# A change to a kernel

A Trainium2 kernel in Tile. Each change is traced through the code before it is run; then its result is given, and at the end why.

## The inputs

From the reference program:

~~~python
kernel_name = 'mk_conv_attn_hybrid_d2_conv_nchw256_1e4387'
~~~

The reference program's inputs, by name, type and shape:

~~~text
x: float32 [4, 256, 64, 64]
L0_conv_w_off: float32 [27, 256, 3, 3]
L0_conv_b_off: float32 [27]
L0_conv_w_conv: float32 [256, 256, 3, 3]
L1_attn_gamma: float32 [256]
L1_attn_beta: float32 [256]
L1_attn_Wq: float32 [256, 256]
L1_attn_Wk: float32 [256, 256]
L1_attn_Wv: float32 [256, 256]
L1_attn_Wg: float32 [256, 256]
L1_attn_bg: float32 [256]
L1_attn_Wo: float32 [256, 256]
L1_attn_bo: float32 [256]
L1_ffn_router_w: float32 [8, 256]
L1_ffn_w1: float32 [8, 256, 256]
L1_ffn_b1: float32 [8, 256]
L1_ffn_w2: float32 [8, 256, 256]
L1_ffn_b2: float32 [8, 256]
~~~

## The kernel

This version passes the check below. Parts that the changes do not touch are left out, as marked.

~~~python
import math
from contextlib import ExitStack
import concourse.bass as bass
import concourse.tile as tile
from concourse import mybir
from concourse.masks import make_identity
from concourse._compat import with_exitstack
F32 = mybir.dt.float32
I32 = mybir.dt.int32
AF = mybir.ActivationFunctionType
ALU = mybir.AluOpType
AX = mybir.AxisListType
PSUM = bass.MemoryType.PSUM
DRAM = bass.MemoryType.DRAM
P = 128
B, C, H, W = 4, 256, 64, 64
HW = H * W
NCH = C // P
K2 = 9
NR = HW // P
NOFF = 3 * K2
QUAD = 32
TH, TW = H + 2, W + 3
HEADS, DHEAD = 8, 32
NE = 8
CR = C + NE
BLK = 512
NT = BLK // P
RB = BLK // W
STEPS = NR * K2
NGB = 10
# ... lines 32 to 37 stand in the diff
EPS = 1e-5
HALVES = 2
HB = NBLK // HALVES
TOK = B * HB * BLK
TB = 256
NTB = TB // P
CAP = TOK + TB
NTILE = (2 * TOK + NE * (TB - 1)) // TB
# ... lines 46 to 49 left out
NG = B * NT
# ... lines 51 to 53 left out
def conv_attn_moe_kernel(
# ... lines 55 to 60 left out
    gamma: bass.AP,
    beta: bass.AP,
# ... lines 63 to 66 left out
    bg: bass.AP,
# ... lines 68 to 75 left out
):
    nc = tc.nc
    V, S, T, G = nc.vector, nc.scalar, nc.tensor, nc.gpsimd
# ... lines 79 to 93 left out
        )
        G.affine_select(
            out=mv, in_=mv, compare_op=ALU.is_ge, fill=0.0, base=size - 1,
            pattern=[[size, P // size], [0, size]], channel_multiplier=-1,
        )
        return m
    def per_channel(ap, name):
        t = const.tile([P, NCH], F32, name=name)
# ... lines 102 to 110 stand in the diff
        return t
    def routed(rows, rw, ps_turned, ps_out, pool, name):
        pr = ps_out.tile([P, len(rows), NE], F32, name=f"{name}_pr", tag="om")
        for n, w in enumerate(rows):
            tp = ps_turned.tile([P, C], F32, name=f"{name}_tp{n}", tag="tp")
            for ch in range(NCH):
                T.transpose(tp[:, ch * P : (ch + 1) * P], w[:, ch * P : (ch + 1) * P], ident)
            wT = pool.tile([P, C], F32, name=f"{name}_wT{n}", tag="sT")
            S.copy(wT, tp)
# ... lines 120 to 124 left out
        for n, w in enumerate(rows):
            V.tensor_copy(w[:, C:], pr[:, n, :])
    issued = []
    def in_turn(ins, others):
        for other in others:
            tc.add_manual_dep(
                ins.ins, other.ins.name,
                mybir.DependencyInfo(mybir.DependencyClass.NoSync, mybir.DependencyReason.DATA),
                reason="order of issue",
            )
    def rstd_of(pool, var, n, name, twice=False, into=None):
        ve = pool.tile([P, n], F32, name=f"{name}_ve", tag=f"ve{n}")
        if twice:
            V.tensor_scalar(ve, var, 1.0 + EPS, EPS * EPS, ALU.mult, ALU.add)
        else:
            V.tensor_scalar(ve, var, EPS, None, ALU.add)
# ... lines 141 to 143 left out
        issued.append(G.tensor_tensor(r, ve, nhalf[:, :n], ALU.pow))
        return r
    def layernorm(pool, dst, src, name, twice=False):
# ... lines 147 to 152 left out
        for i in range(NT):
            V.tensor_scalar(
                dst[:, i, :], src[:, i, :], mv[:, i, 0:1], r[:, i : i + 1],
                ALU.subtract, ALU.mult,
            )
    tables = [dram.tile([TH * TW, 2 * C], F32, name=f"table{b}") for b in range(B)]
    t1 = [
        [dram.tile([P, NT, CR], F32, name=f"t1_{b}_{j}") for j in range(NBLK)]
        for b in range(B)
    ]
    with ExitStack() as actx:
        aw = actx.enter_context(tc.tile_pool(name="a_w", bufs=1))
        ax = actx.enter_context(tc.tile_pool(name="a_x", bufs=2))
        apad = actx.enter_context(tc.tile_pool(name="a_pad", bufs=2))
        ap_ = actx.enter_context(tc.tile_pool(name="a_params", bufs=2))
        atmp = actx.enter_context(tc.tile_pool(name="a_tmp", bufs=1))
        ag = actx.enter_context(tc.tile_pool(name="a_gather", bufs=1))
        asm = actx.enter_context(tc.tile_pool(name="a_sm", bufs=5))
        ast = actx.enter_context(tc.tile_pool(name="a_stage", bufs=2))
        ps_tp = actx.enter_context(tc.tile_pool(name="ps_tp", bufs=4, space=PSUM))
        ps_om = actx.enter_context(tc.tile_pool(name="ps_om", bufs=2, space=PSUM))
        ps_acc = actx.enter_context(tc.tile_pool(name="ps_acc", bufs=2, space=PSUM))
        group_mean = block_diagonal(aw, "group_mean", GROUP, 1.0 / GROUP)
        xraw = {}
        def load_image(b):
            t = ax.tile([P, NCH, HW], F32, name=f"xraw{b}", tag="xraw")
            for ch in range(NCH):
                for h in range(2):
                    cols = slice(h * HW // 2, (h + 1) * HW // 2)
                    nc.sync.dma_start(
                        t[:, ch, cols],
                        x[b, ch * P : (ch + 1) * P].rearrange("p h w -> p (h w)")[:, cols],
                    )
            xraw[b] = t
        load_image(0)
        woff_sb = aw.tile([P, NCH, 3, 3, QUAD], F32, name="woff_sb")
        V.memset(woff_sb, 0.0)
        for ch in range(NCH):
            nc.sync.dma_start(
                woff_sb[:, ch, :, :, :NOFF],
                w_off[ch * P : (ch + 1) * P].rearrange("p (ki kj) o -> p ki kj o", kj=3),
            )
        boff_sb = aw.tile([3 * QUAD, 1], F32, name="boff_sb")
        V.memset(boff_sb, 0.0)
        nc.sync.dma_start(boff_sb[QUAD : QUAD + NOFF], b_off.unsqueeze(1))
        tap_sum = aw.tile([3 * QUAD, NOFF], F32, name="tap_sum")
# ... lines 199 to 221 stand in the diff
        for half in range(2):
            ps = slice(half * 64, half * 64 + 64)
            G.iota(gi[ps, 0], pattern=[[2, NR], [0, K2]], base=half - 1, channel_multiplier=0)
            G.iota(gi[ps, 1], pattern=[[0, NR], [0, K2]], base=-1, channel_multiplier=1)
        V.tensor_copy(grid, gi)
        ti = atmp.tile([P, 2, NR, K2], I32, name="ti", tag="ki32")
# ... lines 228 to 236 stand in the diff
            gm = asm.tile([P, NCH], F32, name=f"gm{b}", tag="gm", bufs=2)
            dv = asm.tile([P, NCH], F32, name=f"dv{b}", tag="dv", bufs=2)
            nb = asm.tile([P, NCH], F32, name=f"nb{b}", tag="nb", bufs=2)
            ve = asm.tile([P, NCH], F32, name=f"ve{b}", tag="gve", bufs=2)
            rs = asm.tile([P, NCH], F32, name=f"rs{b}", tag="grs", bufs=2)
            pm = []
            def stats(ch, j):
                V.bn_stats(st[:, ch, j, :], xr[:, ch, j * BLK : (j + 1) * BLK])
                if j == NBLK - 1:
                    V.bn_aggr(mv[:, ch, :], st[:, ch].rearrange("p j s -> p (j s)"))
            def group_of(src):
                pm.append(ps_om.tile([P, NCH], F32, name=f"pm{b}_{len(pm)}", tag="om"))
                T.matmul(pm[-1], group_mean, src, start=True, stop=True)
            def deviations():
                V.tensor_copy(gm, pm[0])
                V.tensor_tensor(dv, mv[:, :, 0], gm, ALU.subtract)
                V.tensor_tensor(dv, dv, dv, ALU.mult)
                V.tensor_tensor(dv, dv, mv[:, :, 1], ALU.add)
# ... lines 255 to 260 stand in the diff
                    n += 1
            out_.append((n + 1, lambda: group_of(mv[:, :, 0])))
            out_.append((n + 2, deviations))
            out_.append((n + 3, lambda: group_of(dv)))
            out_.append((n + 4, lambda: V.tensor_scalar(ve, pm[1], EPS, None, ALU.add)))
            out_.append(
                (n + 5, lambda: G.tensor_tensor(rs, ve, nhalf[:, :NCH], ALU.pow))
            )
            out_.append((n + 7, shift))
# ... lines 270 to 293 stand in the diff
                    for ch in range(NCH):
                        T.transpose(
                            t["tp"][:, ch * P : (ch + 1) * P], xc[:, ch, i * P : (i + 1) * P],
                            ident,
                        )
                def leave(i):
                    if i == 0:
                        t["zt"] = ast.tile([P, NT, C], F32, name=f"zt{b}_{q}", tag="zt")
                    zt = t["zt"]
                    S.copy(zt[:, i, :], t["tp"])
                    if i < NT - 1:
                        return
# ... lines 306 to 312 stand in the diff
                                zt[yl * W : (yl + 1) * W],
                            )
                def rows_of(n):
                    if n == 0:
                        t["po"] = ps_om.tile([3 * QUAD, RB, W], F32, name=f"po{b}_{q}", tag="om")
                    ch, ki = divmod(n, 3)
                    T.matmul(
                        t["po"], woff_sb[:, ch, ki].rearrange("p kj o -> p (kj o)"),
# ... lines 321 to 327 stand in the diff
                    of = slice(max(0, kj - 1), W - max(0, 1 - kj))
                    S.activation(
                        oc[ps, :, to], t["po"][ps, :, of], AF.Identity, bias=boff_sb[ps]
                    )
                def summed(half):
                    if half == 0:
                        t["pt"] = ps_om.tile([P, NT, NOFF], F32, name=f"pt{b}_{q}", tag="om")
                    ocf = oc.rearrange("p y x -> p (y x)")
                    for i in range(half * 2, half * 2 + 2):
                        T.matmul(
                            t["pt"][:, i, :], ocf[:, i * P : (i + 1) * P], tap_sum,
# ... lines 339 to 414 stand in the diff
        gs = [ag.tile([P, 4 * C], F32, name=f"g{i}") for i in range(NGB)]
        ss, tps, sTs, accs, outs, last_corner = {}, {}, {}, {}, {}, {}
        def split(n):
            b, m = divmod(n, STEPS)
            return b, *divmod(m, K2)
        def gather(n):
            b, r, k = split(n)
            g = G.indirect_dma_start(
                out=gs[n % NGB], out_offset=None, in_=tables[b],
                in_offset=bass.IndirectOffsetOnAxis(
                    ap=params[b][0][:, r, k : k + 1], axis=0
# ... lines 426 to 428 left out
            tc.declare_no_dep(g.ins, group=buffer, reason="ordered by the last corner")
            tc.add_to_no_dep_group(buffer, g.ins)
            return g
        def corner0(n):
            b, r, k = split(n)
            ss[n] = asm.tile([P, C], F32, name=f"s{n}", tag="s")
            first = S.activation(
                ss[n], gs[n % NGB][:, :C], AF.Copy, scale=params[b][1][:, 0, r, k : k + 1]
            )
            tc.add_to_no_dep_group(f"buffer {n % NGB}", first.ins)
        def corner(n, c):
            if 0 <= n < B * STEPS:
                b, r, k = split(n)
                last_corner[n] = V.scalar_tensor_tensor(
                    ss[n], gs[n % NGB][:, c * C : (c + 1) * C],
                    params[b][1][:, c, r, k : k + 1], ss[n], ALU.mult, ALU.add,
                )
        def corners(n):
            corner(n, 1)
            corner(n - 1, 3)
            corner(n, 2)
# ... lines 450 to 456 left out
        def to_sbuf(n):
            sTs[n] = asm.tile([P, C], F32, name=f"sT{n}", tag="sT")
            S.copy(sTs[n], tps.pop(n))
        def product(n):
            b, r, k = split(n)
            if k == 0:
                accs[n // K2] = ps_acc.tile([P, BLK], F32, name=f"acc{b}_{r}", tag="acc")
                for ch in range(NCH):
                    T.matmul(
                        accs[n // K2][:, ch * P : (ch + 1) * P],
# ... lines 467 to 469 left out
                for ch in range(NCH):
                    T.matmul(
                        accs[n // K2][:, C:CR], xraw[b][:, ch, r * P : (r + 1) * P],
# ... lines 473 to 475 left out
            for ch in range(NCH):
                T.matmul(
                    accs[n // K2][:, :CR], sT[:, ch * P : (ch + 1) * P], wconv_sb[:, ch, k, :],
                    start=False, stop=(k == K2 - 1 and ch == NCH - 1),
                )
        def done(tile_):
            b, r = divmod(tile_, NR)
            if r % NT == 0:
                outs[b] = ast.tile([P, NT, CR], F32, name=f"o{b}_{r}", tag="o")
# ... lines 485 to 491 stand in the diff
        )
        order = {nc.vector.engine, nc.scalar.engine, nc.tensor.engine, nc.gpsimd.engine}
        with tc.manual_schedule(engines=order):
            total = B * STEPS
            for n in range(NGB):
                gather(n)
            for n in range(3):
# ... lines 499 to 510 stand in the diff
                    corner0(n + 3)
                if n + 1 < total:
                    corners(n + 2)
                if n < total:
                    turned(n)
                    to_sbuf(n)
                if 0 < n <= total:
                    product(n - 1)
                if n > 1 and (n - 1) % K2 == 0:
                    done((n - 1) // K2 - 1)
                for fn in todo.pop(n, ()):
                    fn()
                if n % 2 == 0 and n + NGB < total:
                    g = gather(n + NGB)
                    tc.add_manual_dep(
                        g.ins, last_corner[n + 1].ins.name,
# ... lines 527 to 534 left out
    early_state = state_pool.tile([P, HB * B * STATE], F32, name="early_state")
    state = [
        [
            early_state[:, (j * B + b) * STATE : (j * B + b + 1) * STATE] if j < HB
            else state_pool.tile([P, STATE], F32, name=f"st{b}_{j}")
            for j in range(NBLK)
        ]
        for b in range(B)
    ]
    t2 = {
        (b, j): dram.tile([P, NT, C], F32, name=f"t2_{b}_{j}")
        for b in range(B) for j in range(HB)
# ... lines 547 to 551 left out
    def transpose_in(psum_pool, src, name):
        for ch in range(NCH):
            tp = psum_pool.tile([P, BLK], F32, name=f"{name}_{ch}", tag="tp")
# ... lines 555 to 560 left out
    att = att_pool.tile([P, NCH, B, B], F32, name="att")
# ... lines 562 to 570 left out
    wctx = ctx.enter_context(ExitStack())
    dw = wctx.enter_context(tc.tile_pool(name="d_w", bufs=1))
    wv_sb = load_weight(dw, wv, "wv_sb")
    wg_sb = load_weight(dw, wg, "wg_sb")
    rw_sb = load_weight(dw, router_w, "rw_sb")
    wo_sb = dw.tile([P, NCH, CR], F32, name="wo_sb")
    nc.sync.dma_start(wo_sb[:, :, :C], wo.rearrange("(ch p) o -> p ch o", p=P))
    bo_sb = dw.tile([P, CR], F32, name="bo_sb")
# ... lines 579 to 584 stand in the diff
        bs = bctx.enter_context(tc.tile_pool(name="b_s", bufs=2))
        bqk = bctx.enter_context(tc.tile_pool(name="b_qk", bufs=2 * B + 3))
        ps_tp = bctx.enter_context(tc.tile_pool(name="ps_tpb", bufs=3, space=PSUM))
        ps_mm = bctx.enter_context(tc.tile_pool(name="ps_mmb", bufs=4, space=PSUM))
        wq_sb = load_weight(bw, wq, "wq_sb")
        wk_sb = load_weight(bw, wk, "wk_sb")
        with ExitStack() as ectx:
            et = ectx.enter_context(tc.tile_pool(name="e_t", bufs=1))
# ... lines 593 to 595 left out
            V.tensor_copy(alike, bo_c.unsqueeze(2).to_broadcast([P, NCH, P]))
            pb = ps_e.tile([P, 2, NE], F32, name="pb", tag="om")
# ... lines 598 to 606 left out
        parts = bw.tile([P, NCH, B * B, NBLK], F32, name="parts")
        for j in range(NBLK):
            qs, ks = [], []
            for b in range(B):
                rows = bt.tile([P, NT, CR], F32, name=f"bt{b}_{j}", tag="t")
                nc.sync.dma_start(rows, t1[b][j])
                t = rows[:, :, :C]
                layernorm(bs, t, t, f"l1_{b}_{j}", twice=True)
                mn = channel_major(b, j)
                for ch, tp in transpose_in(ps_tp, t, f"tpb{b}_{j}"):
                    S.activation(
                        mn[:, ch, :], tp, AF.Identity,
                        scale=gamma_c[:, ch : ch + 1], bias=beta_c[:, ch : ch + 1],
                    )
                q = bqk.tile([P, NCH, BLK], F32, name=f"q{b}_{j}", tag="qk")
                k = bqk.tile([P, NCH, BLK], F32, name=f"k{b}_{j}", tag="qk")
                for w, dst, n in ((wq_sb, q, "q"), (wk_sb, k, "k")):
                    for ch in range(NCH):
                        S.copy(dst[:, ch, :], project(ps_mm, w, mn, ch, f"p{n}{b}_{j}_{ch}"))
                qs.append(q)
                ks.append(k)
            for s_ in range(B):
                for t_ in range(B):
                    for ch in range(NCH):
                        junk = bs.tile([P, BLK], F32, name=f"junk{s_}{t_}{ch}_{j}", tag="junk")
                        V.scalar_tensor_tensor(
                            junk, qs[s_][:, ch, :], 1.0, ks[t_][:, ch, :],
                            ALU.mult, ALU.mult,
                            accum_out=parts[:, ch, s_ * B + t_, j : j + 1],
                        )
        per_ch = bw.tile([P, NCH, B * B], F32, name="per_ch")
        V.tensor_reduce(per_ch, parts, AX.X, ALU.add)
        pl = ps_mm.tile([P, NCH * B * B], F32, name="pl", tag="mm")
        T.matmul(pl, head_sum, per_ch.rearrange("p ch n -> p (ch n)"), start=True, stop=True)
        rows = NCH * B
        lg = bw.tile([P, rows, B], F32, name="lg")
        V.tensor_scalar(lg, pl.rearrange("p (r t) -> p r t", t=B), ATT_SCALE, None, ALU.mult)
        mx = bw.tile([P, rows], F32, name="mx")
        V.tensor_reduce(mx, lg, AX.X, ALU.max)
        V.tensor_tensor(
            lg, lg, mx.unsqueeze(2).to_broadcast([P, rows, B]), ALU.subtract
        )
        S.activation(lg, lg, AF.Exp)
        V.tensor_reduce(mx, lg, AX.X, ALU.add)
        V.reciprocal(mx, mx)
        V.tensor_tensor(
            att.rearrange("p ch s t -> p (ch s) t"), lg,
            mx.unsqueeze(2).to_broadcast([P, rows, B]), ALU.mult,
# ... lines 655 to 657 left out
    gates = route_pool.tile([P, NBLK, 2, NG], F32, name="gates")
    rank_i = route_pool.tile([P, NE], I32, name="rank_i")
# ... lines 660 to 662 left out
    base0_i = route_pool.tile([P, NE], I32, name="base0_i")
# ... lines 664 to 668 left out
    G.affine_select(
        out=earlier, in_=earlier, compare_op=ALU.is_gt, fill=0.0, base=0,
# ... lines 671 to 673 left out
    V.tensor_tensor(not_earlier, earlier, ones, ALU.subtract)
# ... lines 675 to 677 left out
    place_i = route_pool.tile([P, NT], I32, name="place_i")
# ... lines 679 to 685 left out
    G.memset(no_row[:, C : C + 1], float(TOK))
    def over_experts(ap):
        return ap.unsqueeze(2).to_broadcast([P, NG, NE])
    def over_tiles(ap):
        return ap.unsqueeze(1).to_broadcast([P, NG, NE])
    def first_max(pool, lg, name, which):
        m = pool.tile([P, NG], F32, name=f"m{which}_{name}", tag=f"top_m{which}")
        V.tensor_reduce(m, lg, AX.X, ALU.max)
        oh = pool.tile([P, NG, NE], F32, name=f"oh{which}_{name}", tag=f"top_oh{which}", bufs=1)
        V.tensor_tensor(oh, lg, over_experts(m), ALU.is_equal)
        V.tensor_tensor(oh, oh, over_tiles(rank), ALU.mult)
        mr = pool.tile([P, NG], F32, name=f"mr{which}_{name}", tag=f"top_mr{which}")
# ... lines 698 to 700 left out
    bu = ctx.enter_context(tc.tile_pool(name="d_u", bufs=B + 2, side="right"))
    bs = ctx.enter_context(tc.tile_pool(name="d_s", bufs=2, side="right"))
    ps_s = ctx.enter_context(tc.tile_pool(name="ps_sd", bufs=1, space=PSUM))
    with ExitStack() as bctx:
        bt = bctx.enter_context(tc.tile_pool(name="d_t", bufs=2))
# ... lines 706 to 708 left out
        def value(j, t_, ch):
            if t_ == 0 and ch == 0:
                for s_ in range(B):
                    os_[j, s_] = bt.tile(
                        [P, NCH, BLK], F32, name=f"mix{s_}_{j}", tag="o", bufs=B
                    )
            pv = pvs[j, t_, ch] = project(
                ps_mm, wv_sb, channel_major(t_, j), ch, f"pv{t_}_{j}_{ch}"
            )
            if t_ == 0:
                for s_ in range(B):
                    S.activation(
                        os_[j, s_][:, ch, :], pv, AF.Copy, scale=att[:, ch, s_, 0:1]
                    )
        def mixed(j, t_, ch, images=range(B)):
            for s_ in images:
                o, a = os_[j, s_][:, ch, :], att[:, ch, s_, t_ : t_ + 1]
                V.scalar_tensor_tensor(o, pvs[j, t_, ch], a, o, ALU.mult, ALU.add)
        def gate(j, b):
            g = gs[j, b] = bt.tile([P, NCH, BLK], F32, name=f"gate{b}_{j}", tag="g")
            for ch in range(NCH):
                S.activation(
                    g[:, ch, :],
                    project(ps_mm, wg_sb, channel_major(b, j), ch, f"pg{b}_{j}_{ch}"),
                    AF.Sigmoid, bias=bg_c[:, ch : ch + 1],
                )
        def residual(j, b):
            for i in range(0, NT, 2):
                t = ts[j, b, i] = bt.tile(
                    [P, 2, CR], F32, name=f"dt{b}_{j}_{i}", tag="t", bufs=4
                )
                nc.sync.dma_start(t, t1[b][j][:, i : i + 2])
                V.tensor_tensor(t, t, bo_sb.unsqueeze(1).to_broadcast([P, 2, CR]), ALU.add)
        def gated(j, b):
            o, g = os_[j, b], gs.pop((j, b))
            for ch in range(NCH):
                V.tensor_tensor(o[:, ch, :], o[:, ch, :], g[:, ch, :], ALU.mult)
        def output(j, b):
            o = os_.pop((j, b))
            for i in range(0, NT, 2):
                po = ps_o.tile([P, 2, BLK], F32, name=f"po{b}_{j}_{i}", tag="po")
# ... lines 750 to 756 left out
        def added(j, b):
# ... lines 758 to 763 left out
            for i in range(0, NT, 2):
                po, t = pos_.pop((j, b, i)), ts.pop((j, b, i))
                V.tensor_tensor(r[:, i : i + 2, :], po[:, :, :C], t[:, :, :C], ALU.add)
                n = b * NT + i
                V.tensor_tensor(
                    ss[j][:, n : n + 2, :], po[:, :, C:CR], t[:, :, C:], ALU.add
# ... lines 770 to 772 left out
        def stats(j, b):
            x_ = token_major(b, j)
            st = bs.tile([P, NT, V.BN_STATS_DIM], F32, name=f"l3st{b}_{j}", tag="ln_st")
            mv = bs.tile([P, NT, V.BN_AGGR_DIM], F32, name=f"l3mv{b}_{j}", tag="ln_mv")
# ... lines 777 to 780 left out
            rstd_of(
                bs, mv[:, :, 1], NT, f"l3_{b}_{j}", into=lns[j][0][:, b * NT : (b + 1) * NT]
# ... lines 783 to 786 left out
        def shift(j, b):
            r, nb = (x[:, b * NT : (b + 1) * NT] for x in lns[j])
            mv = lns.pop((j, b))
            V.scalar_tensor_tensor(nb, mv[:, :, 0], -1.0, r, ALU.mult, ALU.mult)
        def normed(j, b):
            x_ = token_major(b, j)
            r, nb = lns[j]
            u = us[j, b] = bu.tile([P, NT, ROW], F32, name=f"u{b}_{j}", tag="u")
            S.activation(
                u[:, :, C:], place, AF.Copy, bias=float((b * HB + j % HB) * BLK)
            )
            for i in range(NT):
                n = b * NT + i
                S.activation(
                    u[:, i, :C], x_[:, i, :], AF.Identity,
                    bias=nb[:, n : n + 1], scale=r[:, n : n + 1],
                )
        picked = {}
        def pick(j):
            r, nb = lns.pop(j)
            lg = ss.pop(j)
            mean = bs.tile([P, NG, NE], F32, name=f"mean{j}", tag="lg", bufs=1)
            V.tensor_tensor(mean, over_tiles(rsum), over_experts(nb), ALU.mult)
            V.tensor_tensor(lg, lg, over_experts(r), ALU.mult)
            V.tensor_tensor(lg, lg, mean, ALU.add)
            m1, oh1, mr1 = first_max(bs, lg, f"{j}", 1)
            V.scalar_tensor_tensor(lg, oh1, -3.0e38, lg, ALU.mult, ALU.add)
            m2, oh2, _ = first_max(bs, lg, f"{j}", 2)
            dl = bs.tile([P, NG], F32, name=f"dl{j}", tag="dl")
            V.tensor_tensor(dl, m1, m2, ALU.subtract)
            S.activation(gates[:, j, 0], dl, AF.Sigmoid)
            S.activation(gates[:, j, 1], dl, AF.Sigmoid, scale=-1.0)
            for b in range(B):
                S.copy(us[j, b][:, :, C + 1], mr1[:, b * NT : (b + 1) * NT])
            c = bs.tile([P, NE, NG], F32, name=f"c{j}", tag="c", bufs=1)
            V.tensor_tensor(c.rearrange("p e n -> p n e"), oh1, oh2, ALU.add)
            upto = bs.tile([P, NE, NG], F32, name=f"upto{j}", tag="upto", bufs=1)
            V.tensor_tensor_scan(
                upto.rearrange("p e n -> p (e n)"),
                same_expert.rearrange("p e n -> p (e n)"),
                c.rearrange("p e n -> p (e n)"), 0.0, ALU.mult, ALU.add,
# ... lines 828 to 839 left out
        waiting = []
        scattered = []
        def placed(j):
            pp, oh1, oh2 = picked.pop(j)
            base = bases[j - 1] if j % HB else base0
            pos = bs.tile([P, NG, NE], F32, name=f"pos{j}", tag="lg", bufs=1)
            V.tensor_tensor(
                pos, pp[:, : NE * NG].rearrange("p (e n) -> p n e", n=NG), over_tiles(base),
                ALU.add,
            )
            after = bs.tile([P, NE], F32, name=f"base{j}", tag="base")
            V.tensor_tensor(after, pp[:, NE * NG :], base, ALU.add)
            bases[j] = after
            slots = bs.tile([P, 2, NG], I32, name=f"slots{j}", tag="slots")
            for k, oh in enumerate((oh1, oh2)):
                V.tensor_tensor(oh, oh, pos, ALU.mult)
                row = bs.tile([P, NG], F32, name=f"row{j}_{k}", tag="row")
                V.tensor_reduce(row, oh, AX.X, ALU.add)
                V.tensor_copy(slots[:, k], row)
            waiting.extend(
                (us[j, n // NT], slots, n, k, xs_rows[j // HB])
                for n in range(NG) for k in range(2)
            )
        def scatter(most):
            for _ in range(min(most, len(waiting))):
# ... lines 865 to 871 left out
                scattered.append(s)
                tc.declare_no_dep(s.ins, group="scatter", reason="disjoint rows")
                tc.add_to_no_dep_group("scatter", s.ins)
        def block(j):
# ... lines 876 to 893 left out
            if last:
                placed(j - 1)
# ... lines 896 to 937 left out
        def plan(g):
            base = bases[(g + 1) * HB - 1]
            ends = plan_pool.tile([P, NE], I32, name=f"ends{g}")
            V.tensor_copy(ends, base)
            nt = bs.tile([P, NE], I32, name=f"nt{g}", tag="nt", bufs=1)
            V.tensor_tensor(base, base, base0, ALU.subtract)
            V.tensor_scalar(base, base, float(TB - 1), None, ALU.add)
# ... lines 945 to 951 left out
            for e in range(1, NE):
                V.tensor_tensor(
                    cum[:, e : e + 1], cum[:, e - 1 : e], ntf[:, e : e + 1], ALU.add
# ... lines 955 to 957 left out
            V.tensor_tensor(
                past, tile_f.unsqueeze(2).to_broadcast([P, NTILE, NE]),
                cum.unsqueeze(1).to_broadcast([P, NTILE, NE]), ALU.is_ge,
            )
            ef = bs.tile([P, NTILE], F32, name=f"ef{g}", tag="ef", bufs=1)
            V.tensor_reduce(ef, past, AX.X, ALU.add)
            yield
            V.tensor_tensor(
                past, past, ntf.unsqueeze(1).to_broadcast([P, NTILE, NE]), ALU.mult
            )
            off = bs.tile([P, NTILE], F32, name=f"off{g}", tag="off", bufs=1)
            V.tensor_reduce(off, past, AX.X, ALU.add)
            yield
            V.tensor_tensor(off, tile_f, off, ALU.subtract)
            V.tensor_scalar(off, off, float(TB), None, ALU.mult)
            V.scalar_tensor_tensor(off, ef, float(CAP), off, ALU.mult, ALU.add)
            V.tensor_scalar(off, off, float(NE * CAP), None, ALU.min)
            V.tensor_scalar(ef, ef, float(NE - 1), None, ALU.min)
            tile_row = plan_pool.tile([P, NTILE], I32, name=f"tile_row{g}")
            V.tensor_copy(tile_row, off)
            yield
            tile_e = plan_pool.tile([P, NTILE], I32, name=f"tile_e{g}")
            V.tensor_copy(tile_e, ef)
            tile_rank = plan_pool.tile([P, NTILE], F32, name=f"tile_rank{g}")
            V.tensor_scalar(tile_rank, ef, -1.0, float(NE), ALU.mult, ALU.add)
            plans[g] = ends, tile_row, tile_e, tile_rank
        def fill(g):
            for e in range(-1, NE):
# ... lines 986 to 990 left out
                s = nc.sync.dma_start(
                    xs_rows[g][bass.ds(end, TB)].rearrange("(p t) c -> p t c", p=P),
                    no_row.unsqueeze(1).to_broadcast([P, NTB, ROW]),
                )
                tc.declare_no_dep(s.ins, group="scatter", reason="disjoint rows")
                tc.add_to_no_dep_group("scatter", s.ins)
                yield
        tile_i = bs.tile([P, NTILE], I32, name="tile_i", tag="ef", bufs=1)
# ... lines 999 to 1002 left out
        def experts_in():
            b1_sb = bs.tile([P, NCH, NE], F32, name="b1_sb", tag="b1", bufs=1)
            nc.sync.dma_start(b1_sb, b1.rearrange("(ch p) e -> p ch e", p=P))
            for e in range(NE):
                for w, at in ((w1, 0), (w2, W1ROW)):
                    nc.sync.dma_start(
                        experts[:, e, at : at + NCH * C].rearrange(
# ... lines 1010 to 1021 left out
        for j in range(NBLK):
            block(j)
            if j == HB:
                for _ in plan(0):
                    pass
                for _ in fill(0):
# ... lines 1028 to 1037 left out
    tiles = [(g, q) for g in range(HALVES) for q in range(NTILE)]
# ... lines 1039 to 1046 left out
    def weights1(n):
        g, q = tiles[n]
        which[n] = S.value_load(plans[g][2][0:1, q : q + 1], min_val=0, max_val=NE - 1)
        w1s[n] = mw.tile([P, W1ROW], F32, name=f"w1_{n}", tag="w1")
        S.copy(
            w1s[n], experts[:, bass.ds(which[n], 1), :W1ROW].rearrange("p e w -> p (e w)")
        )
    def weights2(n):
        w2s[n] = mw.tile([P, WROW - W1ROW], F32, name=f"w2_{n}", tag="w2")
        S.copy(
# ... lines 1057 to 1059 left out
    def turned_in(n):
# ... lines 1061 to 1063 left out
        for ch in range(NCH):
# ... lines 1065 to 1071 left out
        V.tensor_scalar(
            second, xt[:, :, C + 1], plans[g][3][:, q : q + 1], float(TOK),
            ALU.not_equal, ALU.mult,
        )
        places[n] = mt.tile([P, NTB], I32, name=f"to{n}", tag="to", bufs=8)
        V.tensor_tensor(places[n], second, xt[:, :, C], ALU.add)
    def hidden(n):
# ... lines 1079 to 1081 left out
        for f in range(NCH):
            ph = ps_h.tile([P, TB], F32, name=f"ph{n}_{f}", tag="h")
# ... lines 1084 to 1088 left out
            S.activation(
                hTs[n][:, f, :], ph, AF.Gelu,
                bias=w[:, NCH * C + f : NCH * C + f + 1],
            )
    def result(n):
# ... lines 1094 to 1096 left out
        py = ps_y.tile([P, NTB, C], F32, name=f"py{n}", tag="y")
# ... lines 1098 to 1104 left out
        V.tensor_tensor(
            y, py, w[:, NCH * C :].unsqueeze(1).to_broadcast([P, NTB, C]), ALU.add
        )
        V.tensor_tensor(y, y, xt[:, :, :C], ALU.add)
        to = places.pop(n)
        for i in range(NTB):
            s = G.indirect_dma_start(
                out=ys_rows[g],
                out_offset=bass.IndirectOffsetOnAxis(ap=to[:, i : i + 1], axis=0),
# ... lines 1114 to 1116 left out
            tc.declare_no_dep(s.ins, group=f"results {g}", reason="disjoint rows")
            tc.add_to_no_dep_group(f"results {g}", s.ins)
    yks, rs, oTs = {}, {}, {}
# ... lines 1120 to 1124 left out
    def ends_at(g, n):
        jb, i = divmod(n, 2)
        return *divmod(jb, B), 2 * i
    def results(g, n):
        j, b, i = ends_at(g, n)
        yv = ys_rows[g].rearrange("(k b j p t) c -> k b j p t c", k=2, b=B, j=HB, p=P)
# ... lines 1131 to 1137 left out
        if g == 0:
            rs[g, n] = spare_buffer(4 + n % 2, HALF).rearrange("p (t c) -> p t c", c=C)
            nc.sync.dma_start(rs[g, n], t2[b, j][:, i : i + 2])
        else:
            rs[g, n] = token_major(b, g * HB + j)[:, i : i + 2]
    def weighed(g, n, k):
        j, b, i = ends_at(g, n)
        r, yk = rs[g, n], yks.pop((g, n, k))
        for t in range(2):
            m = b * NT + i + t
            V.scalar_tensor_tensor(
                r[:, t, :], yk[:, t, :], gates[:, g * HB + j, k, m : m + 1], r[:, t, :],
                ALU.mult, ALU.add,
            )
    def leaving(g, n):
# ... lines 1153 to 1156 left out
        r = rs.pop((g, n))
        tp = (ps_f if g == 0 else ps_tp).tile([P, NCH, 2 * P], F32, name=f"tpo{g}_{n}", tag="tp")
        for ch in range(NCH):
# ... lines 1160 to 1164 left out
    def stored(g, n):
        j, b, i = ends_at(g, n)
        if i:
            first = (g * HB + j) * BLK
# ... lines 1169 to 1174 left out
    between = {}
    def at(n, fn):
# ... lines 1177 to 1186 left out
    for n in range(PIECES):
        when = NTILE + 4 + 2 * n
        at(when, lambda n=n: results(0, n))
# ... lines 1190 to 1192 left out
    with tc.manual_schedule(engines={nc.sync.engine, nc.gpsimd.engine}):
# ... lines 1194 to 1215 left out
        assert not waiting
# ... lines 1217 to 1227 left out
def kernel(**inputs):
# ... lines 1229 to 1254 left out
    for name, v in laid.items():
        v = np.ascontiguousarray(v)
        arrays[f"in_{name}"] = v
        args.append(
            nc.dram_tensor(f"in_{name}", v.shape, mybir.dt.from_np(v.dtype), kind="ExternalInput").ap()
        )
    args.append(nc.dram_tensor("out_0", (B, C, H, W), F32, kind="ExternalOutput").ap())
# ... lines 1262 to 1265 left out
~~~

## The check

Each version is built for the chip and then run in the instruction-level simulator with its race detector on. The run must end, and the outputs must be finite and agree with the reference within bounds. A version can fail by a data race, a semaphore race, a deadlock, NaN or inf, wrong values, a read of memory that it has not written, or a refusal by the build. The simulator fills memory that was never written with NaN and refuses most reads of bytes that still belong to an earlier tile. Tile gives a tile its slot at its first write; tiles of one tag take their slots in the order in which the code first writes them, while other ready work may be reordered; a deadlock over slots is found when the kernel is built.

## Change 1, to the kernel above

~~~diff
--- before.py
+++ after.py
@@ -32,6 +32,7 @@
 AHEAD = NGB + 1
 LOAD_AHEAD = 6
 FIRST = 32
+EARLY = 3
 PERIOD = 22
 NBLK = HW // BLK
 GROUP = 8
@@ -102,9 +103,6 @@
         with nc.allow_non_contiguous_dma(reason="a small vector, one element per partition"):
             nc.sync.dma_start(t, ap.rearrange("(ch p) -> p ch", p=P))
         return t
-    gamma_c = per_channel(gamma, "gamma_c")
-    beta_c = per_channel(beta, "beta_c")
-    bg_c = per_channel(bg, "bg_c")
     def load_weight(pool, ap, name):
         t = pool.tile([P, NCH, ap.shape[1]], F32, name=name)
         nc.sync.dma_start(t, ap.rearrange("(ch p) o -> p ch o", p=P))
@@ -199,23 +197,25 @@
         for kj in range(3):
             ps = slice(kj * QUAD, (kj + 1) * QUAD)
             V.tensor_copy(tap_sum[ps], ident[ps, kj * QUAD : kj * QUAD + NOFF])
-        ocs = [aw.tile([3 * QUAD, RB, W], F32, name=f"oc{n}") for n in range(2)]
+        ocs = [aw.tile([3 * QUAD, RB, W], F32, name=f"oc{n}") for n in range(3)]
         for oc in ocs:
             V.memset(oc, 0.0)
         wconv_sb = aw.tile([P, NCH, K2, CR], F32, name="wconv_sb")
         for ch in range(NCH):
             nc.sync.dma_start(wconv_sb[:, ch, :, :C], w_conv[ch * P : (ch + 1) * P])
         rwc_sb = load_weight(aw, router_w, "rwc_sb")
-        zeros = aw.tile([P, 4 * C], F32, name="zeros")
+        zeros = aw.tile([P, 2 * C], F32, name="zeros")
         G.memset(zeros, 0.0)
-        for b in range(B):
+        def borders(b):
             tv = tables[b].rearrange("(y x) (two c) -> y x two c", x=TW, two=2)
-            zv = zeros.rearrange("p (a two c) -> p a two c", a=2, two=2)
+            zv = zeros.rearrange("p (a two c) -> p a two c", a=1, two=2)
             nc.sync.dma_start(tv[0, 1 : W + 1, 0, :], zeros[:W, :C])
             nc.sync.dma_start(tv[H, 1 : W + 1, 1, :], zeros[:W, :C])
             nc.sync.dma_start(tv[H + 1], zv[:TW, 0])
             nc.sync.dma_start(tv[: H + 1, 0], zv[: H + 1, 0])
-            nc.sync.dma_start(tv[: H + 1, W + 1 :], zv[: H + 1])
+            nc.sync.dma_start(
+                tv[: H + 1, W + 1 :], zv[: H + 1].to_broadcast([H + 1, 2, 2, C])
+            )
         grid = aw.tile([P, 2, NR, K2], F32, name="grid")
         taps = aw.tile([P, 2, NR, K2], F32, name="taps")
         gi = atmp.tile([P, 2, NR, K2], I32, name="gi", tag="ki32")
@@ -228,9 +228,9 @@
         G.iota(ti[:, 0], pattern=[[0, NR], [1, 3], [0, 3]], base=0, channel_multiplier=0)
         G.iota(ti[:, 1], pattern=[[0, NR], [0, 3], [1, 3]], base=0, channel_multiplier=0)
         V.tensor_copy(taps, ti)
-        params = {}
+        params, stores = {}, {}
         def pieces(b):
-            out_ = []
+            first, later = [], []
             xr = xraw[b]
             st = asm.tile([P, NCH, NBLK, V.BN_STATS_DIM], F32, name=f"gst{b}", tag="gst", bufs=1)
             mv = asm.tile([P, NCH, V.BN_AGGR_DIM], F32, name=f"gmv{b}", tag="gmv", bufs=2)
@@ -255,6 +255,7 @@
             def shift():
                 V.scalar_tensor_tensor(nb, gm, -1.0, rs, ALU.mult, ALU.mult)
             n = FIRST
+            out_ = later if b else first
             for ch in range(NCH):
                 for j in range(NBLK):
                     out_.append((n, lambda ch=ch, j=j: stats(ch, j)))
@@ -270,24 +271,29 @@
             n += 8
             xrv = xr.rearrange("p ch (h w) -> p ch h w", w=W)
             tv = tables[b].rearrange("(y x) (two c) -> y x two c", x=TW, two=2)
-            om = atmp.tile([P, NR, NOFF], F32, name=f"om{b}", tag="om")
-            def block(q):
+            om = atmp.tile([P, NR, NOFF], F32, name=f"om{b}", tag="om") if b else None
+            def block(q, at, table=True, offsets=True, alone=False):
+                out_ = [] if alone else later
                 y0 = q * RB - 1
                 lo, hi = max(y0, 0), min(y0 + RB + 2, H)
                 t = {}
+                between = "" if table else "_"
                 def norm(ch):
                     if ch == 0:
                         t["xs"] = apad.tile(
-                            [P, NCH, RB + 2, W], F32, name=f"xs{b}_{q}", tag="xs"
+                            [P, NCH, RB + 2, W], F32, name=f"xs{b}_{q}{between}",
+                            tag=f"xs{between}", bufs=2 if table else 1,
                         )
                         if lo > y0:
                             G.memset(t["xs"][:, :, 0, :], 0.0)
                         if hi < y0 + RB + 2:
                             G.memset(t["xs"][:, :, RB + 1, :], 0.0)
-                    S.activation(
-                        t["xs"][:, ch, lo - y0 : hi - y0], xrv[:, ch, lo:hi], AF.Identity,
-                        bias=nb[:, ch : ch + 1], scale=rs[:, ch : ch + 1],
-                    )
+                    to, of = t["xs"][:, ch, lo - y0 : hi - y0], xrv[:, ch, lo:hi]
+                    scale, bias = rs[:, ch : ch + 1], nb[:, ch : ch + 1]
+                    if alone:
+                        V.tensor_scalar(to, of, scale, bias, ALU.mult, ALU.add)
+                    else:
+                        S.activation(to, of, AF.Identity, bias=bias, scale=scale)
                 def turn(i):
                     xc = t["xs"][:, :, 1 : RB + 1].rearrange("p ch y x -> p ch (y x)")
                     t["tp"] = ps_tp.tile([P, C], F32, name=f"tpx{b}_{q}_{i}", tag="tp")
@@ -306,7 +312,7 @@
                     for yl in range(2):
                         for two in range(2):
                             yy = q * RB + yl + 1 - two
-                            nc.sync.dma_start(
+                            stores[b] = nc.sync.dma_start(
                                 tv[yy : yy + RB - 1 : 2, 1 : W + 1, two, :].rearrange(
                                     "t x c -> x t c"
                                 ),
@@ -321,7 +327,7 @@
                         t["xs"][:, ch, ki : ki + RB],
                         start=(n == 0), stop=(n == NCH * 3 - 1),
                     )
-                oc = ocs[q % 2]
+                oc = ocs[q % 2 if table else 2]
                 def shifted(kj):
                     ps = slice(kj * QUAD, (kj + 1) * QUAD)
                     to = slice(max(0, 1 - kj), W - max(0, kj - 1))
@@ -339,76 +345,118 @@
                             start=True, stop=True,
                         )
                 def kept():
-                    V.tensor_copy(om[:, q * NT : (q + 1) * NT, :], t["pt"])
-                at = n + q * PERIOD
+                    of[q] = om[:, rows_in(q), :] if b else atmp.tile(
+                        [P, NT, NOFF], F32, name=f"om{b}_{q}", tag="om_", bufs=2
+                    )
+                    V.tensor_copy(of[q], t["pt"])
                 out_.append((at, lambda: norm(0)))
                 out_.append((at + 1, lambda: norm(1)))
-                for i in range(NT):
-                    out_.append((at + 3 + 4 * i, lambda i=i: turn(i)))
-                    out_.append((at + 4 + 4 * i, lambda i=i: leave(i)))
-                for m in range(NCH * 3):
-                    out_.append((at + 4 + 2 * m + m // 2, lambda m=m: rows_of(m)))
-                for kj in range(3):
-                    out_.append((at + 18 + kj, lambda kj=kj: shifted(kj)))
-                out_.append((at + 22, lambda: summed(0)))
-                out_.append((at + 23, lambda: summed(1)))
-                out_.append((at + 24, kept))
+                if table:
+                    for i in range(NT):
+                        out_.append((at + 3 + 4 * i, lambda i=i: turn(i)))
+                        out_.append((at + 4 + 4 * i, lambda i=i: leave(i)))
+                if offsets:
+                    for m in range(NCH * 3):
+                        out_.append((at + 4 + 2 * m + m // 2, lambda m=m: rows_of(m)))
+                    for kj in range(3):
+                        out_.append((at + 18 + kj, lambda kj=kj: shifted(kj)))
+                    out_.append((at + 22, lambda: summed(0)))
+                    out_.append((at + 23, lambda: summed(1)))
+                    out_.append((at + 24, kept))
+                return out_
+            of = {}
+            def rows_in(q):
+                return slice(q * NT, (q + 1) * NT)
+            def positions(rows, given, at, each):
+                name = f"{b}_{rows.start}"
+                nr = rows.stop - rows.start
+                shape = [P, 2, nr, K2]
+                t = {}
+                def tmp(key, tag, dtype=F32, shape=shape):
+                    t[key] = atmp.tile(shape, dtype, name=f"{key}{name}", tag=tag)
+                    return t[key]
+                def masked():
+                    S.activation(
+                        tmp("mask", "mask", shape=[P, nr, K2]), given()[:, :, 2 * K2 :],
+                        AF.Sigmoid,
+                    )
+                def placed():
+                    V.tensor_tensor(
+                        tmp("pos", "pos"),
+                        given()[:, :, : 2 * K2].rearrange("p r (k two) -> p two r k", two=2),
+                        grid[:, :, rows], ALU.add,
+                    )
+                def indexed():
+                    p0 = t["p0"]
+                    V.tensor_scalar(
+                        p0[:, 0], p0[:, 0], float(TW), float(TW + 1), ALU.mult, ALU.add
+                    )
+                    V.tensor_tensor(params[b][0][:, rows], p0[:, 0], p0[:, 1], ALU.add)
+                def weighted(corner):
+                    wy, wx = (("hi", "lo")[corner % 2], ("hi", "lo")[corner // 2])
+                    V.tensor_tensor(
+                        params[b][1][:, corner, rows], t[wy][:, 0], t[wx][:, 1], ALU.mult
+                    )
+                def both(key):
+                    V.tensor_tensor(t[key][:, 0], t[key][:, 0], t["mask"], ALU.mult)
+                def add(a, c):
+                    V.tensor_tensor(a, a, c, ALU.add)
+                def clamp():
+                    V.tensor_scalar(t["pos"], t["pos"], -1.0, float(H), ALU.max, ALU.min)
+                def compare():
+                    V.tensor_tensor(tmp("over", "over"), t["p0"], t["pos"], ALU.is_gt)
+                def rest():
+                    V.tensor_tensor(tmp("lo", "over"), t["pos"], t["p0"], ALU.subtract)
+                def other():
+                    V.tensor_scalar(tmp("hi", "pos"), t["lo"], -1.0, 1.0, ALU.mult, ALU.add)
+                done_ = []
+                for i, fn in enumerate((
+                    placed,
+                    lambda: add(t["pos"], taps[:, :, rows]),
+                    clamp,
+                    lambda: V.tensor_copy(tmp("pi", "ki32", I32), t["pos"]),
+                    lambda: V.tensor_copy(tmp("p0", "p0"), t["pi"]),
+                    compare,
+                    lambda: V.tensor_tensor(t["p0"], t["p0"], t["over"], ALU.subtract),
+                    rest,
+                    other,
+                    indexed,
+                    lambda: both("hi"),
+                    lambda: both("lo"),
+                    *(lambda c=c: weighted(c) for c in range(4)),
+                )):
+                    done_.append((at + i // each, fn))
+                done_.append((at + 1, masked))
+                return done_
+            def place_for():
+                params[b] = (
+                    ap_.tile([P, NR, K2], I32, name=f"idx{b}", tag="idx"),
+                    ap_.tile([P, 4, NR, K2], F32, name=f"wts{b}", tag="wts"),
+                )
+            if b:
+                for q in range(NBLK):
+                    block(q, n + q * PERIOD)
+                n += (NBLK - 1) * PERIOD + 25
+                later.append((n - 1, place_for))
+                later.extend(positions(slice(0, NR), lambda: om, n, 1))
+                assert n + 16 <= STEPS - AHEAD, n
+                return later
+            place_for()
             for q in range(NBLK):
-                block(q)
-            n += (NBLK - 1) * PERIOD + 25
-            shape = [P, 2, NR, K2]
-            t = {}
-            def tmp(key, tag, dtype=F32, shape=shape):
-                t[key] = atmp.tile(shape, dtype, name=f"{key}{b}", tag=tag)
-                return t[key]
-            def masked():
-                S.activation(
-                    tmp("mask", "mask", shape=[P, NR, K2]), om[:, :, 2 * K2 :], AF.Sigmoid
-                )
-            def placed():
-                V.tensor_tensor(
-                    tmp("pos", "pos"),
-                    om[:, :, : 2 * K2].rearrange("p r (k two) -> p two r k", two=2),
-                    grid, ALU.add,
-                )
-            def indexed():
-                p0 = t["p0"]
-                params[b] = [ap_.tile([P, NR, K2], I32, name=f"idx{b}", tag="idx")]
-                V.tensor_scalar(
-                    p0[:, 0], p0[:, 0], float(TW), float(TW + 1), ALU.mult, ALU.add
-                )
-                V.tensor_tensor(params[b][0], p0[:, 0], p0[:, 1], ALU.add)
-            def weighted(corner):
-                if corner == 0:
-                    params[b].append(
-                        ap_.tile([P, 4, NR, K2], F32, name=f"wts{b}", tag="wts")
-                    )
-                wy, wx = (("hi", "lo")[corner % 2], ("hi", "lo")[corner // 2])
-                V.tensor_tensor(params[b][1][:, corner], t[wy][:, 0], t[wx][:, 1], ALU.mult)
-            def both(key):
-                V.tensor_tensor(t[key][:, 0], t[key][:, 0], t["mask"], ALU.mult)
-            for fn in (
-                placed,
-                lambda: V.tensor_tensor(t["pos"], t["pos"], taps, ALU.add),
-                lambda: V.tensor_scalar(t["pos"], t["pos"], -1.0, float(H), ALU.max, ALU.min),
-                lambda: V.tensor_copy(tmp("pi", "ki32", I32), t["pos"]),
-                lambda: V.tensor_copy(tmp("p0", "p0"), t["pi"]),
-                lambda: V.tensor_tensor(tmp("over", "over"), t["p0"], t["pos"], ALU.is_gt),
-                lambda: V.tensor_tensor(t["p0"], t["p0"], t["over"], ALU.subtract),
-                lambda: V.tensor_tensor(tmp("lo", "over"), t["pos"], t["p0"], ALU.subtract),
-                lambda: V.tensor_scalar(
-                    tmp("hi", "pos"), t["lo"], -1.0, 1.0, ALU.mult, ALU.add
-                ),
-                indexed,
-                lambda: both("hi"),
-                lambda: both("lo"),
-                *(lambda c=c: weighted(c) for c in range(4)),
-            ):
-                out_.append((n, fn))
-                n += 1
-            out_.append((n - 15, masked))
-            assert n <= STEPS - AHEAD, n
-            return out_
+                early = q < EARLY
+                later_ = block(q, n + 6 * q, offsets=early, alone=True)
+                if early:
+                    later_.extend(
+                        positions(rows_in(q), lambda q=q: of[q], n + 17 * q + 25, 1)
+                    )
+                first.extend(later_)
+            for q in range(EARLY, NBLK):
+                at = (q - 2) * NT * K2 + 12
+                block(q, at, table=False)
+                later.extend(positions(rows_in(q), lambda q=q: of[q], at + 25, 2))
+                assert at + 33 <= q * NT * K2 - AHEAD, q
+            emit(first)
+            return later
         def emit(todo):
             for _, fn in sorted(todo, key=lambda p: p[0]):
                 fn()
@@ -485,7 +533,10 @@
             S.copy(outs[b][:, r % NT, :], accs.pop(tile_)[:, :CR])
             if r % NT == NT - 1:
                 nc.sync.dma_start(t1[b][r // NT], outs[b])
-        emit(pieces(0))
+        borders(0)
+        todo = {}
+        for when, fn in pieces(0):
+            todo.setdefault(when, []).append(fn)
         routed(
             [wconv_sb[:, ch, k, :] for k in range(K2) for ch in range(NCH)], rwc_sb, ps_tp, ps_om,
             asm, "wconv",
@@ -499,12 +550,13 @@
                 corner0(n)
             for n in range(2):
                 corners(n)
-            todo = {}
             for n in range(total + 2):
                 b, at = divmod(n + LOAD_AHEAD, STEPS)
                 if at == 0 or n == 0:
                     if b + 1 < B:
-                        load_image(b + 1)
+                        with tc.issue_after(stores[b].ins):
+                            load_image(b + 1)
+                            borders(b + 1)
                         for when, fn in pieces(b + 1):
                             todo.setdefault(b * STEPS + when, []).append(fn)
                 if n + 3 < total:
@@ -579,6 +631,9 @@
     nc.sync.dma_start(bo_sb[:, :C], bo.partition_broadcast(P))
     bo_c = per_channel(bo, "bo_c")
     rsum = route_pool.tile([P, NE], F32, name="rsum")
+    gamma_c = per_channel(gamma, "gamma_c")
+    beta_c = per_channel(beta, "beta_c")
+    bg_c = per_channel(bg, "bg_c")
     with ExitStack() as bctx:
         bw = bctx.enter_context(tc.tile_pool(name="b_w", bufs=1))
         bt = bctx.enter_context(tc.tile_pool(name="b_t", bufs=3))
~~~

### Trace

1. Hunks in order.
- `EARLY = 3`: new constant.
- `gamma_c`, `beta_c`, `bg_c` loads removed from the top.
- `ocs` grows to three tiles; `zeros` shrinks to `[P, 2*C]`; the border DMAs become `borders(b)`, `zv` has `a=1`, the last DMA broadcasts.
- `stores` dict, lists `first` and `later`.
- `out_ = later if b else first` for the group-norm items.
- `block` gains `at, table, offsets, alone`; tag `xs_` (bufs 1); `norm` on VectorE when `alone`; `om` is None for image 0.
- `stores[b]` records each table store.
- `oc = ocs[q % 2 if table else 2]`.
- `kept` writes `of[q]`, tag `om_` (bufs 2); `positions` works on row slices; `place_for`; image 0 is split into early and late work.
- `borders(0)`, `todo` filled from `pieces(0)`.
- `issue_after(stores[b].ins)` around `load_image` and `borders`.
- The three per-channel loads placed before phase b.

2. Constants. STEPS = 32·9 = 288, AHEAD = 11, NBLK = 8, NT·K2 = 36. For b>0: n = 32+16 = 48, +8 = 56, +7·22+25 = 235; 251 ≤ 277. For image 0: q=3 gives at = 48, 81 ≤ 97; q=7 gives at = 192, 225 ≤ 241. Both asserts hold.

3. Name `of`. Does the dict clash with other uses? `norm` assigns `to, of = ...` and `shifted` assigns `of = slice(...)`, both locals of those functions. `kept` only does `of[q] = ...`, an item store on the dict of `pieces`, created before any call. `emit` is defined before `pieces(0)` runs. No clash.

4. Borders. `zv` is `[128,1,2,256]`. `zv[:TW, 0]` is `[67,2,256]` against `tv[H+1]`; `zv[:65, 0]` against `tv[:65, 0]`. `tv[:65, 65:]` is `[65,2,2,256]`, and the broadcast gives the same with step 0 on dim 1. The Trainium skill, "DMA: Bandwidth & Descriptors", allows a source to repeat and forbids it only for a destination. The last dim stays contiguous. The border regions are disjoint from the stores at columns 1..64: `two=0` rows 1..64, `two=1` rows 0..63. `borders(b+1)` is traced at step 0, 282, 570, before the first gather of that image (n+10 = 288 at step 278 for image 1).

5. `stores[b]` exists? At n=0, `stores[0]` was set inside `emit(first)`, where all eight blocks have `table=True`. At n=282, b=1, `stores[1]` was set by `leave(3)` at steps up to 56+154+16 = 226. At n=570, `pieces(2)` had offset 288, last store at 514. The key is always present. The edge points backward in trace order on the sync queue and forms no cycle: `xraw2` waits for `xraw0`, whose readers (`product` up to k=0 of tile 31, `norm` at 193) are engine work that needs only earlier sync DMAs.

6. Image 0, emitted order in `first`, n = 56. Table work of block q: `norm` at 56+6q, +1; `turn(i)` at 59+6q+4i; `leave(i)` at 60+6q+4i. `turn` overwrites `t["tp"]` and `leave` follows one step later in the block's own dict, before the next turn. Tag `xs` has 2 slots: xs0 first written at 56, xs1 at 62, xs2 at 68, while xs0 is read until `rows_of(5)` at 56+4+12 = 72. Three to four `xs` tiles overlap in trace order. Tag `zt` (2 slots): zt0 spans 60..72, zt1 66..78, zt2 starts at 72. Is this a slot deadlock? This work is traced before `manual_schedule`, so ready work may be reordered; first writes within a tag keep their order.

7. Cycle test on tag `tp` (4 slots). First-write order: 59 (0,0), 63 (0,1), 65 (1,0), 67 (0,2), 69 (1,1), 71 (0,3), 71 (2,0), 73 (1,2), 75 (1,... none; block 1 turns are 65, 69, 73, 77), block 2 turns 71, 75, 79, 83, block 3 turns 77, 81, 85, 89. Order continues: 73 (1,2), 75 (2,1), 77 (1,3), 77 (3,0). tp(2,0) needs xs2, which needs xs0 released. xs0's readers: turns of block 0, all earlier in the order than (2,0), and `rows_of` into po0. tp(1,2) comes after (2,0), so xs1 stays until then, but xs0 frees alone. tp(3,0) needs xs3, hence xs1 freed: (1,3) at 77 sorts before (3,0) because the sort is stable and block 1 was appended first. In general (q,3) at 71+6q ties with (q+2,0) at 71+6q and precedes it. This side closes, provided `rows_of` can run.

8. `zt`: zt(q+2) first written at 72+6q, tied with `leave(3)` of q, which sorts first. tp(q+2,0) is held until zt_q is stored; zt_q's last input tp(q,3) was written earlier. No cycle here.

9. Tag `om` in `ps_om` (2 slots). First writes: pm0, pm1, po0 at 60, po1 at 66, po2 at 72, pt0 at 78, pt1 at 84, pt2 at 90. po0 is released after `shifted` 74..76, which writes `ocs[0]`, freely. po2 then takes that slot. po1 is released after its `shifted` into `ocs[1]`, which needs `rows_of` on xs1 only; pt0 takes that slot. po2's accumulation needs xs2, available after xs0 frees (step 7). So pt0 can be written while po2 is live, `kept` frees it into `om_`, then pt1. Slots resolve.

10. Shared buffer `ocs[0]`. Blocks 0 and 2 both use `ocs[q % 2]` = `ocs[0]`. Block 0 (at 56): `shifted` at 74, 75, 76; `summed` at 78, 79. Block 2 (at 68): `shifted` at 86, 87, 88, after 79. Trace order keeps write, read, write. Block 1 uses `ocs[1]`. Late blocks use `ocs[2]`, memset with the others, 36 steps apart: `shifted` at+18..20, `summed` at+22..23. Values hold.

11. Early `positions`. Start 81+17q: 81, 98, 115; `kept` at 80, 86, 92, each before its `placed`. Sixteen items span 81..96, no overlap with 98. `om_` has 2 slots: om0_2 (92) needs om0_0 freed, read at 81 and 82. pt2 waits for that without a cycle. Tag reuse with `atmp` bufs 1: `lo` takes `over` after the subtract reads it; `rest` reads `pos`, then `hi` takes `pos` and reads only `lo`. `mask` first written at +1, after the previous `both`.

12. Manual region, trace order is engine order. Late `positions` with each=2: block 3 runs 73..80, block 7 runs 217..224. Image 1's run 235..250, no overlap on the one-slot tags. `masked` at +1 precedes `both("hi")` at +5. `om` tags in PSUM: late block q holds po at+4..at+20, pt at+22..24. Image 1 holds pm at 49..52, po at 60+22q'..76+22q', pt at 78..80+22q'. Block 3: po 52..68, pt 70..72. At 52, pm1's reader (n+4) and po: pm0 already freed at 50, so two live. At 60..68: po3 and po1_0; 70: pt3 with po1_0. Image 1 holds at most one at a time: pt1_0 78..80, po1_1 from 82. Check `summed` at at+22 = 78 equals `norm` of the next block only. So the peak is 1+1 = 2.

13. Index reads. Gather n+10 for tile r=4q starts at step 36q−10 (lines 527–534 are left out; an odd partner gives 36q−11). For q=3 that is 97, after 80; q=7, 241 after 224. The first ten gathers read rows 0..1, written early. `corner0(n+3)` is later still. Later writes to `idx0` touch rows that no earlier gather reads.

14. `V.tensor_scalar(to, of, scale, bias, mult, add)`: two fp32 pointer scalars, same partitions, in·rs + nb, equal to the activation. `gamma_c`, `beta_c`, `bg_c` are first read in phases b and d, after their new place. Space: `zeros` −2 KiB, `oc` +2 KiB, `xs_` +5 KiB, `om_` under 1 KiB; the total cannot be formed.

15. Weighing. No fault is certain. The riskiest places are the slot order in `first`, closed by the stable sort ties and `later_` order, and the partial writes of `idx0` during gathers, closed by `assert at + 33 <= q * NT * K2 - AHEAD`. SBUF space is the open risk. The forecast is a pass.

Verdict before the run: it passes the check (chance of passing: 66 in 100).

### Result

The version passed the check. It also gave the right result on a Trainium2 chip.

## Why change 1 passed

A near version deadlocked:

~~~text
DeadlockException: Deadlock detected!
Tile mask0_4_400 (needed by I-401, InstActivation from kernel.py::379) is waiting for a slot of tag 'mask' of pool 'a_tmp' (bufs=1); all of that tag's slots are held by mask0_0_349.
Tile hi0_0_404 (needed by I-405, InstTensorScalarPtr from kernel.py::411) is waiting for a slot of tag 'pos' of pool 'a_tmp' (bufs=1); all of that tag's slots are held by pos0_4_390.
Tile over0_4_436 (needed by I-437, InstTensorTensor from kernel.py::407) is waiting for a slot of tag 'over' of pool 'a_tmp' (bufs=1); all of that tag's slots are held by lo0_0_397.
[cut]
~~~

From that version to this one:

~~~diff
--- before.py
+++ after.py
@@ -448,5 +448,5 @@
                 if early:
                     later_.extend(
-                        positions(rows_in(q), lambda q=q: of[q], n + 6 * q + 25, 1)
+                        positions(rows_in(q), lambda q=q: of[q], n + 17 * q + 25, 1)
                     )
                 first.extend(later_)
~~~

The weakest place was the early `positions` chains of image 0. Their temporaries come from `atmp` (`bufs=1`), so tags `pos`, `over` and `mask` have one slot each. The code hands them on inside a chain: `lo` takes `over`, `hi` takes `pos`. Tile first writes the tiles of one tag in code order, so a later chain's `placed` must not come before an earlier chain's `other`.

`n + 17 * q + 25` starts the chains at 81, 98, 115. Each has 16 items, so block 0 spans 81 to 96 and ends before block 1 begins.

The near version used `n + 6 * q + 25`, with starts 81, 87, 93. Block 1's `placed` (87) then came before block 0's `other` (89), so `pos0_4` took the slot that `hi0_0` needed, as the message says. `pos0_4` is read by block 1's `compare` (92), whose `over0_4` waits on `lo0_0` (written at 88). `lo0_0` is read by `other`, the write of `hi0_0`. That closes the cycle: `hi0_0`, `pos0_4`, `over0_4`, `lo0_0`. `mask0_4` waits on `mask0_0`, whose reader `both("hi")` needs `hi0_0`. The rule comes from the code and the message. That deadlock gave no program, so nothing reached a chip.

The trace in hindsight. Step 11 decided it: "Sixteen items span 81..96, no overlap with 98". Step 15 ranked other places as riskier and did not name this spacing.

Step 12 holds on recount: `pm[0]` spans 49 to 50 and `pm[1]` spans 51 to 52, so image 1 holds one `om` tile in PSUM at a time and the peak of 2 stands. Step 6 is false in "Three to four `xs` tiles overlap": at most three do, since xs0 is last read at 72 and xs3 is first written at 74. This does not change the verdict.

Step 13 guessed the odd gather from left-out lines. The printed gather stands under `if n % 2 == 0`, which gives steps 98 and 242, not 97 and 241; the margin holds either way. Step 5 rested on readers of `xraw` in `product`, whose lines are partly left out. The result settles the SBUF total and the broadcast border DMA; the chip run also gave the right result.

To carry over. When a chain of temporaries from a `bufs=1` pool is repeated per block and merged by sorted step numbers, count the chain's length against the spacing of its starts. Outside `manual_schedule`, if a one-slot tag passes from one tile to another inside the chain, the next chain's first write to that tag should sort after the previous chain's first write of its last tile of that tag.
